# A change to a kernel

A Trainium2 kernel in raw Bass. Each change is traced through the code before it is run; then its result is given, and at the end why.

## The inputs

From the reference program:

~~~python
kernel_name = 'mk_adj_resnorm_d2_adj_r2_6adcec'
_drawn_inputs = setup_inputs
def setup_inputs(seed: int=0):
    np.random.seed(seed)
    _w = jnp.asarray
    def _rec_inputs():
        import jax
        import jax.numpy as jnp
        _gk = jax.random.key(seed)
        x = -0.0002928 + 1 * jax.random.normal(jax.random.fold_in(_gk, 1), (8192, 128), jnp.float32)
        _a = jax.random.bernoulli(jax.random.fold_in(_gk, 2), 0.000488281, (8192, 8192))
        _a = jnp.logical_or(_a, jnp.eye(8192, dtype=bool))
        _af = _a.astype(jnp.float32)
        _af = _af * jax.random.uniform(jax.random.fold_in(_gk, 3), (8192, 8192), jnp.float32, 0.05, 6.10351e-05)
        adj = _af
        return (x, adj)
    x, adj = _rec_inputs()
    def _L0_gnn_setup():
        import jax, jax.numpy as jnp
        import numpy as np
        N_NODES = 8192
        D_FEAT = 128
        key = jax.random.key(seed)
        k1, k2, k3, k4 = jax.random.split(key, 4)
        X = jax.random.normal(k1, (N_NODES, D_FEAT), dtype=jnp.float32)
        A_hat = jax.random.uniform(k2, (N_NODES, N_NODES), dtype=jnp.float32) / N_NODES
        w = jax.random.uniform(k3, (N_NODES,), dtype=jnp.float32)
        W_agg = jax.random.normal(k4, (D_FEAT, D_FEAT), dtype=jnp.float32) / np.sqrt(D_FEAT)
        return {'X': X, 'A_hat': A_hat, 'w': w, 'W_agg': W_agg}
    _L0_gnn_all = _L0_gnn_setup()
    _L0_gnn_in = {k: v for k, v in _L0_gnn_all.items() if k in ('w', 'W_agg')}
    del _L0_gnn_all
    def _L1_gnn_setup():
        import jax, jax.numpy as jnp
        import numpy as np
        N = 8192
        F_IN = 128
        F_OUT = 128
        EPS = 0.0001
        key = jax.random.key(seed)
        k1, k2, k3 = jax.random.split(key, 3)
        features = jax.random.normal(k1, (N, F_IN), dtype=jnp.float32)
        adj = jax.random.uniform(k2, (N, N), dtype=jnp.float32)
        limit = float(np.sqrt(6.0 / (F_IN + F_OUT)))
        weight = jax.random.uniform(k3, (F_IN, F_OUT), dtype=jnp.float32, minval=-limit, maxval=limit)
        return {'features': features, 'adj': adj, 'weight': weight}
    _L1_gnn_all = _L1_gnn_setup()
    _L1_gnn_in = {k: v for k, v in _L1_gnn_all.items() if k in ('weight',)}
    del _L1_gnn_all
    return {'x': x, 'adj': adj, 'L0_gnn_w': _L0_gnn_in['w'], 'L0_gnn_W_agg': _L0_gnn_in['W_agg'], 'L1_gnn_weight': _L1_gnn_in['weight']}
def setup_inputs(seed=0):
    import zlib
    import numpy as np
    out = dict(_drawn_inputs(seed))
    spreads = {}
    factors = {}
    for name, (base, spread) in spreads.items():
        noise = np.random.default_rng([zlib.crc32(name.encode()), seed]).standard_normal(out[name].shape)
        drawn = base * np.exp(spread * noise) if base else spread * noise
        out[name] = jnp.asarray(drawn.astype(out[name].dtype))
    for name, factor in factors.items():
        out[name] = (out[name] * factor).astype(out[name].dtype)
    return out
~~~

## The kernel

This version passes the check below.

~~~python
import numpy as np
import concourse.bass as bass
from concourse import mybir
from contextlib import ExitStack
F32 = mybir.dt.float32
F32R = mybir.dt.float32r
ALU = mybir.AluOpType
ACT = mybir.ActivationFunctionType
AX = mybir.AxisListType
P = 128
N = 8192
D = 128
ROWS = 512
SUB = ROWS // P
NROW = N // ROWS
TILES = 4
Q = P // 4
HALF = ROWS // 2
GROUPS = HALF // Q
SCOLS = 2 * ROWS
NSB = N // SCOLS
KT = N // P
XT = SCOLS // P
LAST_ROW = NROW // 2
LN_EPS = 1e-5
OUT_EPS = 1e-4
def build(nc, x, adj, w, w_agg, weight, out):
    assert NROW * ROWS == N and NSB * SCOLS == N and SCOLS == 2 * ROWS and NROW % 4 == 0
    n_pass1 = NROW * NSB
    partial = nc.dram_tensor("partial", (NROW, P, ROWS), F32, kind="Internal").ap()
    a_rows = adj.rearrange("(r s p) (c k) -> r c p s k", s=SUB // 2, p=P, k=ROWS)
    a_squares = adj.rearrange("(r g i) (q k) -> r q i g k", g=GROUPS, i=Q, k=P)
    x_in_order = x.rearrange("(c u p t) d -> c p u t d", u=2, t=TILES, p=P)
    out_in_order = out.rearrange("(r p t) d -> r p t d", t=TILES, p=P)
    w_in_order = w.rearrange("(r p t) -> p r t", t=TILES, p=P)
    with ExitStack() as ctx:
        def sb(name, shape, dt=F32):
            return ctx.enter_context(nc.sbuf_tensor(name, shape, dt))
        def ps(name, shape):
            return ctx.enter_context(nc.psum_tensor(name, shape, F32))
        def sem(name):
            return ctx.enter_context(nc.semaphore(name))
        x_hi = sb("x_hi", [P, KT, D], F32R)
        x_lo = sb("x_lo", [P, KT, D], F32R)
        z_hi = sb("z_hi", [P, KT, D], F32R)
        z_lo = sb("z_lo", [P, KT, D], F32R)
        x1_last = sb("x1_last", [P, KT])
        raw_p = sb("raw_p", [P, 2, HALF * ROWS // P])
        raw_d = sb("raw_d", [P, 2, HALF * ROWS // P])
        a_hi = sb("a_hi", [P, 2 * TILES, ROWS], F32R)
        a_lo = sb("a_lo", [P, 2 * TILES, ROWS], F32R)
        ident = sb("ident", [P, P])
        zeros = sb("zeros", [P, ROWS], F32R)
        w0 = sb("w0", [P, D])
        w1 = sb("w1", [P, D])
        w1_row = sb("w1_row", [P, D])
        w_in = sb("w_in", [P, NROW, TILES])
        exp_w = sb("exp_w", [P, KT])
        gate = sb("gate", [P, SUB + KT])
        keep = sb("keep", [P, KT])
        minus_half = sb("minus_half", [P, SUB])
        out_eps = sb("out_eps", [P, 1])
        x_in = sb("x_in", [P, 2, XT, D])
        agg = sb("agg", [P, ROWS])
        part_out = sb("part_out", [P, ROWS])
        part_in = sb("part_in", [P, 2, ROWS])
        act_out = sb("act_out", [P, 2, SUB, D])
        inv_sum = sb("inv_sum", [P, SUB])
        v = sb("v", [P, SUB, D])
        sq = sb("sq", [P, SUB, D])
        y = sb("y", [P, SUB, D])
        mean = sb("mean", [P, SUB])
        var = sb("var", [P, SUB])
        rstd = sb("rstd", [P, SUB])
        turned_p = ps("turned_p", [P, TILES, HALF])
        turned_d = ps("turned_d", [P, TILES, HALF])
        acc = ps("acc", [P, 2, ROWS])
        acc_z = ps("acc_z", [P, ROWS])
        sums = acc_z[:, 0:SUB]
        dense = ps("dense", [P, SUB, D])
        p_loaded = [sem(f"p_loaded{h}") for h in range(2)]
        d_loaded = [sem(f"d_loaded{h}") for h in range(2)]
        p_turned = sem("p_turned")
        p_hi = sem("p_hi")
        p_lo = sem("p_lo")
        p_mul = sem("p_mul")
        d_turned = sem("d_turned")
        d_hi = sem("d_hi")
        d_lo = sem("d_lo")
        d_mul = sem("d_mul")
        x_loaded = [sem(f"x_loaded{v}") for v in range(2)]
        x_hi_ready = sem("x_hi_ready")
        x_ready = sem("x_ready")
        w_loaded = sem("w_loaded")
        weights_loaded = sem("weights_loaded")
        weights_ready = sem("weights_ready")
        ident_ready = sem("ident_ready")
        zeros_ready = sem("zeros_ready")
        exp_done = sem("exp_done")
        gate_step = sem("gate_step")
        pool_step = sem("pool_step")
        agg_ready = sem("agg_ready")
        part_ready = sem("part_ready")
        part_stored = sem("part_stored")
        part_loaded = [sem(f"part_loaded{v}") for v in range(2)]
        dense_done = sem("dense_done")
        inv_done = sem("inv_done")
        act_done = sem("act_done")
        act_read = sem("act_read")
        row_out = sem("row_out")
        y_stored = sem("y_stored")
        pool_through = sem("pool_through")
        dve_step = sem("dve_step")
        last_var = sem("last_var")
        last_rstd = sem("last_rstd")
        last_y = sem("last_y")
        last_stored = sem("last_stored")
        def at1(r, c):
            return r * NSB + (NSB - 1) - c
        def at2(a, b, second, c):
            if second:
                return start2(a, b, True) + (NSB - 1 - c)
            return a * (2 * (NSB + 1) - 1) + b * (NSB + 1) + c + n_pass1
        def start2(a, b, second):
            if second:
                return a * (2 * (NSB + 1) - 1) + b * (NSB + 1) + (n_pass1 + NSB)
            return a * (2 * (NSB + 1)) + b * (NSB + 1) + n_pass1
        def multiplied_before(n):
            return n * 2 + 2
        def wide(ap):
            return ap.unsqueeze(2).to_broadcast([P, SUB, D])
        def row_sum(g, step, dst, src):
            half = D // 2
            step(g.tensor_tensor(sq[:, :, 0:half], src[:, :, 0:half], src[:, :, half:D], ALU.add))
            while half > 2:
                half //= 2
                step(g.tensor_tensor(sq[:, :, 0:half], sq[:, :, 0:half],
                                     sq[:, :, half:2 * half], ALU.add))
            step(g.tensor_tensor(dst, sq[:, :, 0], sq[:, :, 1], ALU.add))
        def norm(g, step, dst, inv_root):
            row_sum(g, step, mean[:, :], v)
            step(g.tensor_scalar(mean[:, :], mean[:, :], 1.0 / D, None, ALU.mult))
            step(g.tensor_tensor(v[:, :, :], v[:, :, :], wide(mean[:, :]), ALU.subtract))
            step(g.tensor_tensor(sq[:, :, :], v[:, :, :], v[:, :, :], ALU.mult))
            row_sum(g, step, var[:, :], sq)
            step(g.tensor_scalar(var[:, :], var[:, :], 1.0 / D, LN_EPS, ALU.mult, ALU.add))
            inv_root(step)
            return g.tensor_tensor(dst, v[:, :, :], wide(rstd[:, :]), ALU.mult)
        def restore_x1(g, step, tiles):
            step(g.tensor_tensor(v[:, :, :], z_hi[:, tiles, :].bitcast(F32),
                                 z_lo[:, tiles, :].bitcast(F32), ALU.add))
            step(g.tensor_copy(v[:, :, D - 1], x1_last[:, tiles]))
        def add_relu1(g, step, which):
            step(g.tensor_tensor(sq[:, :, :], act_out[:, which], wide_eps, ALU.add))
            step(g.tensor_tensor(v[:, :, :], v[:, :, :], sq[:, :, :], ALU.add))
        wide_eps = out_eps[:, :].unsqueeze(2).to_broadcast([P, SUB, D])
        block = ctx.enter_context(nc.Block())
        @block.sync
        def _(sp):
            def load_squares(dst, loaded, row, q0):
                for q in range(4):
                    sp.dma_start(dst[q * Q:(q + 1) * Q, :].rearrange("p (g k) -> p g k", k=P),
                                 a_squares[row, q0 + q]).then_inc(loaded, 16)
            def load_p(n, h, r, c):
                sp.dma_start(raw_p[:, h].rearrange("p (s k) -> p s k", k=ROWS),
                             a_rows[r * 2 + h, c * 2 + 1]).then_inc(p_loaded[h], 16)
                sp.sem_inc(p_loaded[h], 48)
            def load(n, r, c, by_dve=False):
                for h in range(2):
                    sp.wait_ge(p_turned, n * 2 + (h + 1))
                    if by_dve:
                        load_squares(raw_p[:, h], p_loaded[h], r * 2 + h, c * XT + TILES)
                    else:
                        load_p(n, h, r, c)
                    sp.wait_ge(d_turned, n * 2 + (h + 1))
                    load_squares(raw_d[:, h], d_loaded[h], r * 2 + h, c * XT)
            with sp.Fori(0, NROW // 2) as a:
                for b in range(2):
                    with sp.Fori(0, NSB) as k:
                        for by_dve in (False, True):
                            with sp.If(k + a > NSB - 1 if by_dve else k + a < NSB):
                                load((a * 2 + b) * NSB + k, a * 2 + b, k * -1 + (NSB - 1), by_dve)
            with sp.Fori(0, NROW // 4) as a:
                for b in range(2):
                    with sp.Fori(a, NSB) as c:
                        load(at2(a, b, False, c), a * 2 + b, c)
                    with sp.Fori(0, a + 1) as j:
                        load(start2(a, b, True) + j, a * -2 + (NROW - 1 - b), j * -1 + (NSB - 1))
            sp.wait_ge(last_y, 1)
            sp.dma_start(out_in_order[LAST_ROW], y[:, :, :]).then_inc(last_stored, 16)
            sp.wait_ge(last_stored, 16)
        @block.tensor
        def _(pe):
            def turn(n, h):
                pe.wait_ge(p_loaded[h], n * 64 + 64)
                for t in range(TILES):
                    for s in range(HALF // P):
                        last = nc.tensor.transpose(
                            turned_p[:, t, s * P:(s + 1) * P],
                            raw_p[:, h, s * ROWS + t:(s + 1) * ROWS:TILES], ident[:, :])
                last.then_inc(p_turned, 1)
            def product(dst, left, right):
                return nc.tensor.matmul(dst, left, right, start=False, stop=False,
                                        skip_group_check=True)
            def piece(dst, hi, lo, c, part, h):
                rows = slice(h * HALF, (h + 1) * HALF)
                for t in range(TILES):
                    stationary, turned = c * XT + part * TILES + t, part * TILES + t
                    product(dst[:, rows], lo[:, stationary, :], a_hi[:, turned, rows])
                    product(dst[:, rows], hi[:, stationary, :], a_hi[:, turned, rows])
                    last = product(dst[:, rows], hi[:, stationary, :], a_lo[:, turned, rows])
                return last
            def multiply(n, c, dst, hi, lo, z_rows=None, next_if=None, between=None):
                for h in range(2):
                    pe.wait_ge(p_lo, n * 2 + (h + 1))
                    if h:
                        if next_if is True:
                            turn(n + 1, 0)
                        elif next_if is not False:
                            with pe.If(next_if):
                                turn(n + 1, 0)
                    elif z_rows is None:
                        turn(n, 1)
                    last_p = piece(dst, hi, lo, c, 1, h)
                    if z_rows is None:
                        last_p.then_inc(p_mul, 1)
                    pe.wait_ge(d_lo, n * 2 + (h + 1))
                    last_d = piece(dst, hi, lo, c, 0, h)
                    if z_rows is None:
                        last_d.then_inc(d_mul, 1)
                    else:
                        pe.wait_ge(row_out, z_rows + 1)
                        piece(acc_z, z_hi, z_lo, c, 1, h).then_inc(p_mul, 1)
                        piece(acc_z, z_hi, z_lo, c, 0, h).then_inc(d_mul, 1)
                    if between and h == 0:
                        between()
            def dense_layer(count, weights):
                pe.wait_ge(agg_ready, count + 2)
                pe.wait_ge(act_done, count)
                pe.wait_ge(weights_ready, 1)
                for t in range(TILES):
                    last = nc.tensor.matmul(dense[:, t, :], agg_tile(t), weights[:, :],
                                            start=True, stop=True)
                return last
            def row_sums(count):
                pe.wait_ge(agg_ready, count + 2)
                for t in range(TILES):
                    nc.tensor.matmul(sums[:, t:t + 1], agg_tile(t), ident[:, D - 1:D],
                                     start=True, stop=True)
            def agg_tile(t):
                return agg[:, t:ROWS:TILES]
            pe.sem_inc(p_turned, 2)
            pe.sem_inc(p_mul, 2)
            pe.sem_inc(d_turned, 2)
            pe.sem_inc(d_mul, 2)
            pe.sem_inc(act_read, 2)
            pe.sem_inc(agg_ready, 2)
            pe.sem_inc(act_done, 1)
            pe.sem_inc(row_out, 1)
            pe.wait_ge(ident_ready, 1)
            pe.wait_ge(zeros_ready, 1)
            turn(0, 0)
            with pe.Fori(0, NROW // 2) as a:
                for b in range(2):
                    r = a * 2 + b
                    for c in reversed(range(NSB)):
                        n = at1(r, c)
                        if c == NSB - 2:
                            pe.wait_ge(part_ready, r)
                            nc.tensor.matmul(acc_z[:, :], zeros[:, 0:P], zeros[:, :],
                                             start=True, stop=True)
                        pe.wait_ge(x_ready, NSB - c)
                        if c == NSB - 1:
                            pe.wait_ge(agg_ready, r + 1)
                            nc.tensor.matmul(acc[:, b, :], zeros[:, 0:P], zeros[:, :],
                                             start=True, stop=True)
                            def finish0():
                                if b:
                                    dense_layer(r, w0).then_inc(dense_done, 1)
                                else:
                                    with pe.If(a > 0):
                                        dense_layer(r, w0).then_inc(dense_done, 1)
                            multiply(n, c, acc[:, b, :], x_hi, x_lo, next_if=a < c, between=finish0)
                            continue
                        with pe.If(a > c):
                            multiply(n, c, acc[:, b, :], x_hi, x_lo, z_rows=2 * c + 2,
                                     next_if=c == 0)
                        with pe.If(a < c + 1):
                            multiply(n, c, acc[:, b, :], x_hi, x_lo,
                                     next_if=True if c == 0 else a < c)
            dense_layer(NROW, w0).then_inc(dense_done, 1)
            def finish2(count):
                row_sums(count)
                dense_layer(count, w1).then_inc(dense_done, 1)
            def block2(a, b, second):
                before = a * 4 + (NROW + 2 * b + second)
                def finish():
                    if b or second:
                        finish2(before)
                    else:
                        with pe.If(a > 0):
                            finish2(before)
                def superblock(c):
                    pe.wait_ge(row_out, min(2 * c + 3, NROW + 1))
                    def between():
                        if c == (NSB - 1 if second else 0):
                            finish()
                        elif not second and c < NROW // 4:
                            with pe.If(a > c - 1):
                                finish()
                    end = second and b and c == NSB - NROW // 4
                    multiply(at2(a, b, second, c), c, acc[:, second, :], z_hi, z_lo,
                             next_if=(a < NROW // 4 - 1) if end else True, between=between)
                pe.wait_ge(agg_ready, before + 1)
                nc.tensor.matmul(acc[:, second, :], zeros[:, 0:P], zeros[:, :], start=True, stop=True)
                for c in reversed(range(NSB)) if second else range(NSB):
                    if (c == NSB - 1) if second else (c >= NROW // 4 - 1):
                        superblock(c)
                    elif second and c < NSB - NROW // 4:
                        continue
                    else:
                        with pe.If(c + a > NSB - 2 if second else a < c + 1):
                            superblock(c)
            with pe.Fori(0, NROW // 4) as a:
                for b in range(2):
                    for second in (0, 1):
                        block2(a, b, second)
            finish2(2 * NROW)
        @block.scalar
        def _(act):
            def load_x(k):
                act.dma_start(x_in[:, k % 2].rearrange("p (u t) d -> p u t d", u=2),
                              x_in_order[NSB - 1 - k]).then_inc(x_loaded[k % 2], 16)
            load_x(0)
            def high_x(k):
                act.wait_ge(x_loaded[k % 2], 16 * (k // 2 + 1))
                nc.scalar.activation(x_hi[:, (NSB - 1 - k) * XT:(NSB - k) * XT, :], x_in[:, k % 2],
                                     ACT.Copy).then_inc(x_hi_ready, 1)
            def high(n, h):
                rows = slice(h * HALF, (h + 1) * HALF)
                act.wait_ge(p_turned, n * 2 + (h + 3))
                act.wait_ge(p_mul, n * 2 + (h + 1))
                nc.scalar.activation(a_hi[:, TILES:, rows], turned_p[:, :, :], ACT.Copy
                                     ).then_inc(p_hi, 1)
                act.wait_ge(d_turned, n * 2 + (h + 3))
                act.wait_ge(d_mul, n * 2 + (h + 1))
                nc.scalar.activation(a_hi[:, 0:TILES, rows], turned_d[:, :, :], ACT.Copy
                                     ).then_inc(d_hi, 1)
            def aggregate(nxt, b):
                act.wait_ge(d_mul, multiplied_before(nxt * NSB))
                nc.scalar.activation(agg[:, :], acc[:, b, :], ACT.Copy
                                     ).then_inc(agg_ready, 1)
            def relu0(nxt, b):
                act.wait_ge(dense_done, nxt)
                act.wait_ge(act_read, nxt)
                act.wait_ge(gate_step, 3)
                for s in range(SUB):
                    last = nc.scalar.activation(act_out[:, b, s, :], dense[:, s, :], ACT.Relu,
                                                scale=gate[:, bass.ds(nxt * SUB + s, 1)])
                last.then_inc(act_done, 1)
            def relu1(n2, second):
                act.wait_ge(dense_done, n2 + NROW)
                act.wait_ge(inv_done, n2)
                act.wait_ge(act_read, n2 + NROW)
                for s in range(SUB):
                    last = nc.scalar.activation(act_out[:, second, s, :], dense[:, s, :], ACT.Relu,
                                                scale=inv_sum[:, s:s + 1])
                last.then_inc(act_done, 1)
            def first_row_block():
                high_x(0)
                load_x(1)
                act.dma_start(w_in[:, :, :], w_in_order).then_inc(w_loaded, 16)
                act.dma_start(w0[:, :], w_agg).then_inc(weights_loaded, 16)
                act.dma_start(w1[:, :], weight).then_inc(weights_loaded, 16)
                act.dma_start(w1_row[:, :], weight[D - 1:D, :].to_broadcast([P, D])
                              ).then_inc(weights_loaded, 16)
                for k in range(NSB):
                    high(k, 0)
                    if k + 1 < NSB:
                        high_x(k + 1)
                    high(k, 1)
                    if k + 2 < NSB:
                        act.wait_ge(x_ready, k + 1)
                        load_x(k + 2)
                act.wait_ge(w_loaded, 16)
                nc.scalar.activation(exp_w[:, :], w_in[:, :, :].rearrange("p r t -> p (r t)"), ACT.Exp,
                                     scale=-1.0).then_inc(exp_done, 1)
            def row_block(r, b):
                high(r * NSB, 0)
                aggregate(r, 1 - b)
                high(r * NSB, 1)
                relu0(r, 1 - b)
                with act.Fori(1, NSB) as k:
                    for h in range(2):
                        high(r * NSB + k, h)
            first_row_block()
            row_block(1, 1)
            with act.Fori(1, NROW // 2) as a:
                for b in range(2):
                    row_block(a * 2 + b, b)
            aggregate(NROW, 1)
            relu0(NROW, 1)
            with act.Fori(0, NROW // 4) as a:
                for b in range(2):
                    for second in (0, 1):
                        before = a * 4 + (2 * b + second)
                        left = a + 1 if second else NSB - a
                        with act.Fori(0, left) as j:
                            for h in range(2):
                                high(start2(a, b, second) + j, h)
                            with act.If(j < 1):
                                if b or second:
                                    relu1(before, 1 - second)
                                else:
                                    with act.If(a > 0):
                                        relu1(before, 1)
            relu1(NROW, 1)
        @block.vector
        def _(dve):
            nc.vector.memset(zeros[:, :].bitcast(F32), 0.0).then_inc(zeros_ready, 1)
            def gates():
                dve.wait_ge(exp_done, 1)
                nc.vector.tensor_scalar(exp_w[:, :], exp_w[:, :], 1.0, None, ALU.add
                                        ).then_inc(gate_step, 1)
                dve.wait_ge(gate_step, 1)
                nc.vector.reciprocal(gate[:, SUB:], exp_w[:, :]).then_inc(gate_step, 1)
                dve.wait_ge(gate_step, 2)
                nc.vector.tensor_scalar(keep[:, :], gate[:, SUB:], -1.0, 2.0, ALU.mult, ALU.add
                                        ).then_inc(gate_step, 1)
            def turn(turned, raw):
                return nc.vector.transpose(
                    turned[:, :, :].rearrange("p t (g i) -> p t g i", g=GROUPS),
                    raw.rearrange("p (g i t) -> p t g i", g=GROUPS, t=TILES))
            def low(n, h, by_dve=None):
                rows = slice(h * HALF, (h + 1) * HALF)
                if by_dve is not None:
                    with dve.If(by_dve):
                        dve.wait_ge(p_loaded[h], n * 64 + 64)
                        dve.wait_ge(p_lo, n * 2 + h)
                        turn(turned_p, raw_p[:, h]).then_inc(p_turned, 1)
                dve.wait_ge(d_loaded[h], n * 64 + 64)
                dve.wait_ge(d_lo, n * 2 + h)
                turn(turned_d, raw_d[:, h]).then_inc(d_turned, 1)
                dve.wait_ge(p_hi, n * 2 + (h + 1))
                nc.vector.tensor_tensor(a_lo[:, TILES:, rows], turned_p[:, :, :],
                                        a_hi[:, TILES:, rows].bitcast(F32), ALU.subtract
                                        ).then_inc(p_lo, 1)
                dve.wait_ge(d_hi, n * 2 + (h + 1))
                nc.vector.tensor_tensor(a_lo[:, 0:TILES, rows], turned_d[:, :, :],
                                        a_hi[:, 0:TILES, rows].bitcast(F32), ALU.subtract
                                        ).then_inc(d_lo, 1)
            def save_part(nxt):
                dve.wait_ge(d_mul, multiplied_before(nxt * NSB))
                dve.wait_ge(row_out, nxt)
                nc.vector.tensor_copy(part_out[:, :], acc_z[:, :]).then_inc(part_ready, 1)
            with dve.Fori(0, NROW // 2) as a:
                for b in range(2):
                    r = a * 2 + b
                    low(r * NSB, 0)
                    if b:
                        save_part(r)
                    else:
                        with dve.If(a > 0):
                            save_part(r)
                    low(r * NSB, 1)
                    with dve.Fori(1, NSB) as k:
                        for h in range(2):
                            low(r * NSB + k, h, k + a > NSB - 1)
                    if not b:
                        with dve.If(a < 1):
                            gates()
            save_part(NROW)
            def aggregate(count, nxt, which):
                dve.wait_ge(d_mul, multiplied_before(nxt))
                dve.wait_ge(part_loaded[which], count)
                nc.vector.tensor_tensor(agg[:, :], acc[:, which, :], part_in[:, which, :], ALU.add).then_inc(agg_ready, 1)
            def inverse(n2):
                dve.wait_ge(dense_done, n2 + NROW)
                nc.vector.reciprocal(inv_sum[:, :], sums).then_inc(inv_done, 1)
            with dve.Fori(0, NROW // 4) as a:
                for b in range(2):
                    for second in (0, 1):
                        before = a * 4 + (2 * b + second)
                        left = a + 1 if second else NSB - a
                        begin = start2(a, b, second)
                        def previous(what, *args):
                            if b or second:
                                what(*args)
                            else:
                                with dve.If(a > 0):
                                    what(*args)
                        with dve.Fori(0, left) as j:
                            low(begin + j, 0)
                            with dve.If(j < 1):
                                previous(aggregate, a * 32 + 16 * (b + second), begin,
                                         1 - second)
                            low(begin + j, 1)
                            with dve.If(j < 1):
                                previous(inverse, before)
            aggregate(NROW * 8, n_pass1 + NROW // 2 * (NSB + 1), 1)
            inverse(NROW)
            count = [0]
            def step(ins):
                count[0] += 1
                ins.then_inc(dve_step, 1)
                dve.wait_ge(dve_step, count[0])
            tiles = slice(LAST_ROW * SUB, (LAST_ROW + 1) * SUB)
            dve.wait_ge(pool_through, 1)
            restore_x1(nc.vector, step, tiles)
            dve.wait_ge(act_done, 2 * NROW + 1)
            add_relu1(nc.vector, step, 1)
            def root_by_pool(step):
                dve.sem_inc(last_var, 1)
                dve.wait_ge(last_rstd, 1)
            norm(nc.vector, step, y[:, :, :], root_by_pool).then_inc(last_y, 1)
        @block.gpsimd
        def _(pool):
            g = nc.gpsimd
            g.memset(ident[:, :], 0.0).then_inc(pool_step, 1)
            pool.wait_ge(pool_step, 1)
            g.affine_select(out=ident[:, :], in_=ident[:, :], compare_op=ALU.not_equal, fill=1.0,
                            base=0, pattern=[[-1, P]], channel_multiplier=1).then_inc(ident_ready, 1)
            g.memset(minus_half[:, :], -0.5).then_inc(pool_step, 1)
            g.memset(out_eps[:, :], OUT_EPS).then_inc(pool_step, 1)
            for k in range(NSB):
                tiles = slice((NSB - 1 - k) * XT, (NSB - k) * XT)
                pool.wait_ge(x_hi_ready, k + 1)
                g.tensor_tensor(x_lo[:, tiles, :], x_in[:, k % 2], x_hi[:, tiles, :].bitcast(F32),
                                ALU.subtract).then_inc(x_ready, 1)
            pool.wait_ge(weights_loaded, 48)
            g.tensor_tensor(w1[:, :], w1[:, :], w1_row[:, :], ALU.subtract).then_inc(weights_ready, 1)
            pool.wait_ge(gate_step, 3)
            pool.wait_ge(pool_step, 3)
            def inv_root(step):
                step(g.tensor_tensor(rstd[:, :], var[:, :], minus_half[:, :], ALU.pow))
            def counter():
                pool.sem_clear(pool_step)
                count = [0]
                def step(ins):
                    count[0] += 1
                    ins.then_inc(pool_step, 1)
                    pool.wait_ge(pool_step, count[0])
                return step, count
            def row_block0(r, b):
                step, count = counter()
                tiles = bass.ds(r * SUB, SUB)
                pool.wait_ge(part_ready, r + 1)
                pool.dma_start(partial[r], part_out[:, :]).then_inc(part_stored, 16)
                step(g.tensor_tensor(v[:, :, :], x_hi[:, tiles, :].bitcast(F32),
                                     x_lo[:, tiles, :].bitcast(F32), ALU.add))
                step(g.tensor_tensor(v[:, :, :], v[:, :, :], wide(keep[:, tiles]), ALU.mult))
                pool.wait_ge(act_done, r + 2)
                step(g.tensor_tensor(v[:, :, :], v[:, :, :], act_out[:, b], ALU.add))
                pool.sem_inc(act_read, 1)
                step(norm(g, step, y[:, :, :], inv_root))
                step(g.tensor_copy(x1_last[:, tiles], y[:, :, D - 1]))
                step(g.memset(y[:, :, D - 1:D], 1.0))
                step(g.tensor_tensor(z_hi[:, tiles, :], y[:, :, :],
                                     zeros[:, :].bitcast(F32).rearrange("p (t d) -> p t d", t=SUB),
                                     ALU.add))
                pool.wait_ge(part_stored, r * 16 + 16)
                g.tensor_tensor(z_lo[:, tiles, :], y[:, :, :], z_hi[:, tiles, :].bitcast(F32),
                                ALU.subtract).then_inc(row_out, 1)
            pool.wait_ge(zeros_ready, 1)
            with pool.Fori(0, NROW // 2) as a:
                for b in range(2):
                    row_block0(a * 2 + b, b)
            def load_part(r, which):
                pool.dma_start(part_in[:, which, :], partial[r]).then_inc(part_loaded[which], 16)
            def row_block1(a, b, second):
                r = a * -2 + (NROW - 1 - b) if second else a * 2 + b
                step, count = counter()
                restore_x1(g, step, bass.ds(r * SUB, SUB))
                pool.wait_ge(act_done, a * 4 + (NROW + 2 + 2 * b + second))
                add_relu1(g, step, second)
                pool.sem_inc(act_read, 1)
                pool.wait_ge(y_stored, a * 64 + 16 * (2 * b + second))
                step(norm(g, step, y[:, :, :], inv_root))
                pool.dma_start(out_in_order[r], y[:, :, :]).then_inc(y_stored, 16)
            pool.wait_ge(part_stored, NROW * 16)
            load_part(0, 0)
            load_part(NROW - 1, 1)
            with pool.Fori(0, NROW // 4) as a:
                for b in range(2):
                    for second in (0, 1):
                        pool.wait_ge(agg_ready, a * 4 + (NROW + 3 + 2 * b + second))
                        load_part(a * -2 + (NROW - 2 - b) if second else a * 2 + (b + 1), second)
                        if second and b:
                            with pool.If(a < NROW // 4 - 1):
                                row_block1(a, b, second)
                        else:
                            row_block1(a, b, second)
            pool.wait_ge(y_stored, 16 * (NROW - 1))
            pool.sem_inc(pool_through, 1)
            pool.wait_ge(last_var, 1)
            g.tensor_tensor(rstd[:, :], var[:, :], minus_half[:, :], ALU.pow).then_inc(last_rstd, 1)
            for loaded in part_loaded:
                pool.wait_ge(loaded, (NROW // 2 + 1) * 16)
_INS = ["x", "adj", "L0_gnn_w", "L0_gnn_W_agg", "L1_gnn_weight"]
def kernel(**inputs):
    import concourse.bacc as bacc
    from concourse.bass_utils import run_bass_kernel_spmd
    nc = bacc.Bacc("TRN2", target_bir_lowering=False, num_devices=1)
    arrays, args = {}, []
    for name in _INS:
        a = np.ascontiguousarray(inputs[name])
        arrays[name] = a
        args.append(nc.dram_tensor(name, a.shape, mybir.dt.from_np(a.dtype), kind="ExternalInput").ap())
    out = nc.dram_tensor("y_out", (N, D), F32, kind="ExternalOutput").ap()
    build(nc, *args, out)
    return run_bass_kernel_spmd(nc, [arrays], core_ids=[0]).results[0]["y_out"]
~~~

## The check

Each version is built for the chip and then run in the instruction-level simulator with its race detector on. The run must end, and the outputs must be finite and agree with the reference within bounds. A version can fail by a data race, a semaphore race, a deadlock, NaN or inf, wrong values, a read of memory that it has not written, or a refusal by the build. The simulator fills memory that was never written with NaN and refuses most reads of bytes that still belong to an earlier tile.

## Change 1, to the kernel above

~~~diff
--- before.py
+++ after.py
@@ -50,6 +50,7 @@
         a_hi = sb("a_hi", [P, 2 * TILES, ROWS], F32R)
         a_lo = sb("a_lo", [P, 2 * TILES, ROWS], F32R)
         ident = sb("ident", [P, P])
+        minus_ident = sb("minus_ident", [P, P], F32R)
         zeros = sb("zeros", [P, ROWS], F32R)
         w0 = sb("w0", [P, D])
         w1 = sb("w1", [P, D])
@@ -61,9 +62,9 @@
         minus_half = sb("minus_half", [P, SUB])
         out_eps = sb("out_eps", [P, 1])
         x_in = sb("x_in", [P, 2, XT, D])
+        part_in = x_in[:, 0].rearrange("p (w s) d -> p w (s d)", w=2)
         agg = sb("agg", [P, ROWS])
         part_out = sb("part_out", [P, ROWS])
-        part_in = sb("part_in", [P, 2, ROWS])
         act_out = sb("act_out", [P, 2, SUB, D])
         inv_sum = sb("inv_sum", [P, SUB])
         v = sb("v", [P, SUB, D])
@@ -86,6 +87,7 @@
         p_mul = sem("p_mul")
         d_turned = sem("d_turned")
         d_hi = sem("d_hi")
+        d_less_hi = sem("d_less_hi")
         d_lo = sem("d_lo")
         d_mul = sem("d_mul")
         x_loaded = [sem(f"x_loaded{v}") for v in range(2)]
@@ -212,6 +214,12 @@
                 return last
             def multiply(n, c, dst, hi, lo, z_rows=None, next_if=None, between=None):
                 for h in range(2):
+                    if z_rows is None:
+                        pe.wait_ge(d_hi, n * 2 + (h + 1))
+                        product(turned_d[:, TILES - 1, :], minus_ident[:, :],
+                                a_hi[:, TILES - 1, h * HALF:(h + 1) * HALF]).then_inc(d_less_hi, 1)
+                    else:
+                        pe.sem_inc(d_less_hi, 1)
                     pe.wait_ge(p_lo, n * 2 + (h + 1))
                     if h:
                         if next_if is True:
@@ -224,7 +232,7 @@
                     last_p = piece(dst, hi, lo, c, 1, h)
                     if z_rows is None:
                         last_p.then_inc(p_mul, 1)
-                    pe.wait_ge(d_lo, n * 2 + (h + 1))
+                    pe.wait_ge(d_lo, n * 4 + (2 * h + 4))
                     last_d = piece(dst, hi, lo, c, 0, h)
                     if z_rows is None:
                         last_d.then_inc(d_mul, 1)
@@ -258,7 +266,9 @@
             pe.sem_inc(act_done, 1)
             pe.sem_inc(row_out, 1)
             pe.wait_ge(ident_ready, 1)
-            pe.wait_ge(zeros_ready, 1)
+            pe.wait_ge(zeros_ready, 2)
+            nc.tensor.matmul(turned_d[:, TILES - 1, :], zeros[:, 0:P], zeros[:, 0:HALF],
+                             start=True, stop=True).then_inc(d_lo, 2)
             turn(0, 0)
             with pe.Fori(0, NROW // 2) as a:
                 for b in range(2):
@@ -336,7 +346,7 @@
                 act.wait_ge(x_loaded[k % 2], 16 * (k // 2 + 1))
                 nc.scalar.activation(x_hi[:, (NSB - 1 - k) * XT:(NSB - k) * XT, :], x_in[:, k % 2],
                                      ACT.Copy).then_inc(x_hi_ready, 1)
-            def high(n, h):
+            def high(n, h, by_pe=None):
                 rows = slice(h * HALF, (h + 1) * HALF)
                 act.wait_ge(p_turned, n * 2 + (h + 3))
                 act.wait_ge(p_mul, n * 2 + (h + 1))
@@ -346,6 +356,15 @@
                 act.wait_ge(d_mul, n * 2 + (h + 1))
                 nc.scalar.activation(a_hi[:, 0:TILES, rows], turned_d[:, :, :], ACT.Copy
                                      ).then_inc(d_hi, 1)
+                def last_low():
+                    act.wait_ge(d_less_hi, n * 2 + (h + 1))
+                    nc.scalar.activation(a_lo[:, TILES - 1, rows], turned_d[:, TILES - 1, :],
+                                         ACT.Copy).then_inc(d_lo, 1)
+                if by_pe is None:
+                    last_low()
+                else:
+                    with act.If(by_pe):
+                        last_low()
             def aggregate(nxt, b):
                 act.wait_ge(d_mul, multiplied_before(nxt * NSB))
                 nc.scalar.activation(agg[:, :], acc[:, b, :], ACT.Copy
@@ -385,19 +404,19 @@
                 act.wait_ge(w_loaded, 16)
                 nc.scalar.activation(exp_w[:, :], w_in[:, :, :].rearrange("p r t -> p (r t)"), ACT.Exp,
                                      scale=-1.0).then_inc(exp_done, 1)
-            def row_block(r, b):
+            def row_block(r, b, a=None):
                 high(r * NSB, 0)
                 aggregate(r, 1 - b)
                 high(r * NSB, 1)
                 relu0(r, 1 - b)
                 with act.Fori(1, NSB) as k:
                     for h in range(2):
-                        high(r * NSB + k, h)
+                        high(r * NSB + k, h, None if a is None else k + a < NSB)
             first_row_block()
             row_block(1, 1)
             with act.Fori(1, NROW // 2) as a:
                 for b in range(2):
-                    row_block(a * 2 + b, b)
+                    row_block(a * 2 + b, b, a)
             aggregate(NROW, 1)
             relu0(NROW, 1)
             with act.Fori(0, NROW // 4) as a:
@@ -418,6 +437,9 @@
         @block.vector
         def _(dve):
             nc.vector.memset(zeros[:, :].bitcast(F32), 0.0).then_inc(zeros_ready, 1)
+            dve.wait_ge(ident_ready, 1)
+            nc.vector.tensor_scalar(minus_ident[:, :], ident[:, :], -1.0, None, ALU.mult
+                                    ).then_inc(zeros_ready, 1)
             def gates():
                 dve.wait_ge(exp_done, 1)
                 nc.vector.tensor_scalar(exp_w[:, :], exp_w[:, :], 1.0, None, ALU.add
@@ -431,7 +453,7 @@
                 return nc.vector.transpose(
                     turned[:, :, :].rearrange("p t (g i) -> p t g i", g=GROUPS),
                     raw.rearrange("p (g i t) -> p t g i", g=GROUPS, t=TILES))
-            def low(n, h, by_dve=None):
+            def low(n, h, by_dve=None, by_pe=None):
                 rows = slice(h * HALF, (h + 1) * HALF)
                 if by_dve is not None:
                     with dve.If(by_dve):
@@ -439,16 +461,24 @@
                         dve.wait_ge(p_lo, n * 2 + h)
                         turn(turned_p, raw_p[:, h]).then_inc(p_turned, 1)
                 dve.wait_ge(d_loaded[h], n * 64 + 64)
-                dve.wait_ge(d_lo, n * 2 + h)
+                dve.wait_ge(d_lo, n * 4 + (2 * h + 2))
                 turn(turned_d, raw_d[:, h]).then_inc(d_turned, 1)
                 dve.wait_ge(p_hi, n * 2 + (h + 1))
                 nc.vector.tensor_tensor(a_lo[:, TILES:, rows], turned_p[:, :, :],
                                         a_hi[:, TILES:, rows].bitcast(F32), ALU.subtract
                                         ).then_inc(p_lo, 1)
+                if by_dve is not None:
+                    with dve.If(by_dve):
+                        low_d(n, h, rows, TILES, 2)
+                    with dve.If(by_pe):
+                        low_d(n, h, rows, TILES - 1, 1)
+                else:
+                    low_d(n, h, rows, TILES - 1, 1)
+            def low_d(n, h, rows, tiles, count):
                 dve.wait_ge(d_hi, n * 2 + (h + 1))
-                nc.vector.tensor_tensor(a_lo[:, 0:TILES, rows], turned_d[:, :, :],
-                                        a_hi[:, 0:TILES, rows].bitcast(F32), ALU.subtract
-                                        ).then_inc(d_lo, 1)
+                nc.vector.tensor_tensor(a_lo[:, 0:tiles, rows], turned_d[:, 0:tiles, :],
+                                        a_hi[:, 0:tiles, rows].bitcast(F32), ALU.subtract
+                                        ).then_inc(d_lo, count)
             def save_part(nxt):
                 dve.wait_ge(d_mul, multiplied_before(nxt * NSB))
                 dve.wait_ge(row_out, nxt)
@@ -465,7 +495,7 @@
                     low(r * NSB, 1)
                     with dve.Fori(1, NSB) as k:
                         for h in range(2):
-                            low(r * NSB + k, h, k + a > NSB - 1)
+                            low(r * NSB + k, h, k + a > NSB - 1, k + a < NSB)
                     if not b:
                         with dve.If(a < 1):
                             gates()
~~~

### Trace

1. The hunks, in order.
- New `minus_ident`, SBUF [128,128] F32R.
- `part_in` becomes a view of `x_in[:, 0]`; its own tensor is dropped.
- New semaphore `d_less_hi`.
- `multiply`: when `z_rows is None`, PE adds `-a_hi[:, 3]` onto `turned_d[:, 3, :]`; otherwise a bare `sem_inc`.
- PE's `d_lo` wait becomes `4n + 2h + 4`.
- PE prologue: `zeros_ready >= 2`, a zero matmul into `turned_d[:, 3, :]`, `d_lo += 2`.
- ScalarE `high`: `last_low` copies `turned_d[:, 3, :]` to `a_lo[:, 3]`, `d_lo += 1`; `row_block` passes `k + a < NSB`.
- VectorE writes `minus_ident`, `zeros_ready += 1`.
- VectorE `low`: `d_lo` wait becomes `4n + 2h + 2`; `low_d` covers 3 tiles (+1) or 4 tiles (+2).

2. Constants and banks. NROW = 16, NSB = 8, TILES = 4, HALF = 256, XT = 8. `turned_d` is [128, 4, 256] fp32, 1 KiB per tile and 4 KiB per partition. `turned_p` is also 4 KiB, a whole number of banks, so with a bank-aligned start tiles 0 and 1 of `turned_d` fill one 2 KiB bank and tiles 2 and 3 fill the next. PSUM use is unchanged: 2 + 2 + 2 + 1 + 1 = 8 banks. SBUF gains 512 B and loses 4 KiB per partition.

3. `part_in`. `x_in[:, 0]` is 8 × 128 = 1024 floats, viewed as [128, 2, 512], the old shape. Can `load_part` overwrite bytes still being read? The readers of `x_in` are `high_x` (ScalarE) and the GpSimd `x_lo` subtraction. GpSimd reaches `load_part` after `pool.wait_ge(act_done, r + 2)` for r = 15, which follows PE's dense layer, which follows `pe.wait_ge(x_ready, NSB - c)` up to 8. `x_ready` = 8 comes from the last subtraction, itself behind `x_hi_ready` = 8. That chain of waits orders the reuse.

4. `minus_ident` and `zeros_ready`. VectorE waits `ident_ready >= 1`, reads `ident`, writes all of `minus_ident`, and raises `zeros_ready` to 2. PE waits for 2 before any use, and 2 needs both increments. GpSimd keeps `pool.wait_ge(zeros_ready, 1)`. Can the second increment meet it? Only if the `tensor_scalar` completed before the memset. The Trainium skill, "PSUM — Partial Sum Buffer", states that the VectorE queue is strict FIFO; it does not state completion order there. This remains a minor candidate for a semaphore race.

5. Do the three engines choose the same branch? With k = 7 − c, PE uses `z_rows` when c < 7 and a > c, that is k ≥ 1 and k + a > 7. VectorE's `by_dve` is `k + a > NSB - 1` for k ≥ 1. ScalarE skips `last_low` when `k + a < NSB` is false. For rows 0 and 1, a = 0, `by_pe` is None, and k + 0 < 8 always holds. In pass 2 all three take the PE path. At a = 4: k = 3 gives 7, PE path everywhere; k = 4 gives 8, DVE path everywhere. At a = 7, k = 7: DVE path. The branches agree.

6. Counts. Let m = 2n + h. `d_less_hi` rises by 1 per half on either path, so `act.wait_ge(d_less_hi, m + 1)` is reachable. `d_lo` starts at 2 and rises by 2 per half (1 + 1, or 2), reaching 2m + 4 after half m. PE waits 4n + 2h + 4 = 2m + 4: m = 0 needs 4, m = 1 needs 6. VectorE's transpose waits 2m + 2, the total after half m − 1; for m = 0 that is the prologue matmul. Both contributions for half m + 1 sit behind that transpose, so an even value cannot be filled early.

7. Deadlock? For m = 0: PE `turn(0, 0)` gives `p_turned` = 3; VectorE turns, `d_turned` = 3; ScalarE gives `p_hi` = 1 and `d_hi` = 1; PE's product gives `d_less_hi` = 1; ScalarE `last_low` and VectorE `low_d` give `d_lo` = 4. PE's new wait `d_hi >= m + 1` needs `p_turned >= m + 3`. For h = 1, `turn(n, 1)` was issued in h = 0, before the wait. For h = 0, `turn(n, 0)` was issued in the previous multiply or, for n = 0, in the PE prologue. It also needs `p_mul` and `d_mul` ≥ m + 1, given by half m − 1, earlier in PE's stream. No cycle forms.

8. Value of the new product. `product` has `start=False`, so it adds only where the written-bits are set. The prologue matmul with `start=True` clears the bits of the second bank and sets those of tile 3's columns on all 128 partitions. No other `start=True` matmul targets `turned_d`, and VectorE's transposes leave the bits alone, as the Trainium skill, "PSUM — Partial Sum Buffer", states. The product therefore adds `-a_hi` onto the transposed data, giving the low part. Both operands are F32R in SBUF, and the output is 256 fp32 columns, inside one bank. `last_low` reads PSUM on ScalarE and writes F32R, like the `a_hi` copy above it.

9. Byte-level order on tile 3. Transpose (VectorE), `d_turned`, ScalarE copy, `d_hi`, PE product, `d_less_hi`, `last_low`, `d_lo`, next transpose. The write to `a_lo[:, 3, rows]` follows `act.wait_ge(d_mul, m + 1)`, so older PE reads are over. Every link has its wait.

10. Bank-level order. On the PE path, `low_d(n, h, rows, TILES - 1, 1)` reads `turned_d[:, 0:3, :]`, which includes tile 2, in the second bank. Its only wait is `dve.wait_ge(d_hi, n * 2 + (h + 1))`. PE's product writes tile 3, same bank, all four quadrants, and its only wait is `pe.wait_ge(d_hi, n * 2 + (h + 1))`. At n = 0, h = 0 both are released by `d_hi` = 1. Is either ordered behind the other?
- VectorE never waits on `d_less_hi`.
- PE's `p_lo` wait comes after the product and concerns the instruction before `low_d`.
- PE's `d_lo >= 4` wait also comes after the product.
- `last_low` reads tile 3 after `d_less_hi >= 1` only, so it is unordered against VectorE's read of tile 2 as well.

The Trainium skill, "PSUM — Partial Sum Buffer", states that two engines on one bank and quadrant collide even at disjoint columns and even read against read. Before the change, ScalarE's and VectorE's accesses to `turned_d` were chained by `d_turned`, `d_hi` and `d_lo`; the new split breaks that chain within one bank.

11. Weighing. Space, shapes, counts, branch agreement and accumulation all close. The unordered pair of step 10, PE's write of tile 3 against VectorE's read of tile 2, exists on every schedule from the first half-block, with ScalarE's read as a second such pair. The `zeros_ready >= 1` wait of step 4 is only possible and is reached later. The accesses touch disjoint bytes, so a pass would need the detector to ignore bank sharing, but the check counts bank conflicts as races. The forecast is a data race by PSUM bank conflict.

Verdict before the run: it fails with a data race (chance of passing: 30 in 100).

### Result

The version failed with a data race.

~~~text
PsumBankConflict: PSUM bank conflict (core 0): PE WRITE(turned_d) and the earlier DVE READ(turned_d) both use PSUM bank 3, partitions 0-31, and nothing orders them: the earlier instruction is DVE instruction #5 and engine PE is only synchronized with DVE instructions through #3.
Prior Instruction I-7874 : DVE TensorTensor wait:S[d_hi]>=R[DVE_tmp_7869] out=[dt.float32r@a_lo_set:[[4096, 128], [512, 3], [1, 256]]] in=[dt.float32@turned_d_set:[[1024, 128], [1, 768]], dt.float32@a_hi_set:[[4096, 128], [512, 3], [1, 256]]] op=AluOpType.subtract  update:S[d_lo]++1
Current Instruction I-1080 :  PE Matmult wait:S[d_hi]>=R[PE_tmp_1077] out=[dt.float32@turned_d_set+768:[[1024, 128], [1, 256]]] in=[dt.float32r@a_hi_set+1536:[[4096, 128], [1, 256]], dt.float32r@minus_ident_set:[[128, 128], [1, 128]]] start_tensor_calc=False stop_tensor_calc=False tile_size=(128, 128) tile_position=(0, 0)  update:S[d_less_hi]++1
~~~

## Trying a fix

Step 10 found it: I-7874 is `low_d` reading 768 columns of `turned_d`, I-1080 the product at +768, both in bank 3. Waiting on `d_less_hi` would still leave `last_low` unordered against `low_d`, so the split must fall between banks: tiles 0-1 for VectorE, tiles 2-3 for PE and ScalarE.

~~~diff
--- before.py
+++ after.py
@@ -217,6 +217,8 @@
                     if z_rows is None:
                         pe.wait_ge(d_hi, n * 2 + (h + 1))
-                        product(turned_d[:, TILES - 1, :], minus_ident[:, :],
-                                a_hi[:, TILES - 1, h * HALF:(h + 1) * HALF]).then_inc(d_less_hi, 1)
+                        for t in range(TILES // 2, TILES):
+                            less_hi = product(turned_d[:, t, :], minus_ident[:, :],
+                                              a_hi[:, t, h * HALF:(h + 1) * HALF])
+                        less_hi.then_inc(d_less_hi, 1)
                     else:
                         pe.sem_inc(d_less_hi, 1)
@@ -268,6 +270,6 @@
             pe.wait_ge(ident_ready, 1)
             pe.wait_ge(zeros_ready, 2)
-            nc.tensor.matmul(turned_d[:, TILES - 1, :], zeros[:, 0:P], zeros[:, 0:HALF],
-                             start=True, stop=True).then_inc(d_lo, 2)
+            nc.tensor.matmul(turned_d[:, TILES // 2:TILES, :].rearrange("p t k -> p (t k)"),
+                             zeros[:, 0:P], zeros[:, :], start=True, stop=True).then_inc(d_lo, 2)
             turn(0, 0)
             with pe.Fori(0, NROW // 2) as a:
@@ -359,5 +361,6 @@
                 def last_low():
                     act.wait_ge(d_less_hi, n * 2 + (h + 1))
-                    nc.scalar.activation(a_lo[:, TILES - 1, rows], turned_d[:, TILES - 1, :],
+                    nc.scalar.activation(a_lo[:, TILES // 2:TILES, rows],
+                                         turned_d[:, TILES // 2:TILES, :],
                                          ACT.Copy).then_inc(d_lo, 1)
                 if by_pe is None:
@@ -472,7 +475,7 @@
                         low_d(n, h, rows, TILES, 2)
                     with dve.If(by_pe):
-                        low_d(n, h, rows, TILES - 1, 1)
+                        low_d(n, h, rows, TILES // 2, 1)
                 else:
-                    low_d(n, h, rows, TILES - 1, 1)
+                    low_d(n, h, rows, TILES // 2, 1)
             def low_d(n, h, rows, tiles, count):
                 dve.wait_ge(d_hi, n * 2 + (h + 1))
~~~

`low_d` then reads only bank 2 on the PE path, while the products and `last_low` stay in bank 3, ordered by `d_less_hi`. Semaphore totals are unchanged. One 512-column zero matmul sets the written-bits of both tiles; two with `start=True` would clear each other's. The risk left is a second race hidden so far, perhaps in the `part_in` reuse, but its chain of waits holds. Chance of passing: 85 in 100.

The patched version passed the check.

The run confirms that a split at the bank boundary clears the conflict; the patched version was not run on a chip. The patch cures the fault and keeps VectorE's read free to overlap the products and `last_low`. It gives up the three-to-one split: tile 2 moves to PE and ScalarE. One forecast phrase is wrong: "two with `start=True` would clear each other's"; only the later clears the earlier's. Nor must the split fall between banks: `low_d` could instead have waited for `last_low`'s increment of `d_lo`, which would order it behind the product and `last_low` (not run). No hunk was tested alone.

## Why change 1 failed

The rule is the one that step 10 took from the page on PSUM: two engines need an order per bank and quadrant, even on disjoint columns.

In the original kernel VectorE read all four tiles, but PE never touched `turned_d`, and `d_hi` ordered that read behind ScalarE's.

A chip would be harmed when the two overlap: that page reports status 1004 and wrong data for colliding reads (not run).

The trace in hindsight. Step 10 decided it, naming the exact pair and their shared `d_hi` wait. Step 2 assumed a bank-aligned start for `turned_d`; the message agrees with it, placing offset 768 in bank 3. The result settles step 11's doubt: the detector reports bank sharing on disjoint bytes. Step 7 is off by one half: `p_mul` and `d_mul` start at 2 and rise by 1 per half, so m + 1 is already reached by half m − 2, not half m − 1; its finding that no cycle forms stands.

The second pair of step 10, `last_low` against VectorE's read of tile 2, was not reported, and the patched version does not have it, since that VectorE read stops at tile 1 there.

Step 4's candidate is no race. An increment that a wait did not count is safe when it is ordered after the increments that the wait did count, and VectorE issues the memset's increment ahead of the `tensor_scalar`'s. `pool.wait_ge(zeros_ready, 1)` stands unchanged in the patched version, and the checker accepts it; that settles nothing about the chip.

To carry over. When a change splits work on one PSUM tensor between engines, convert the split to 2 KiB banks. If two engines' slices share a bank and quadrant, check that one waits on the other's completion, directly or through a chain of waits, not merely that both wait on the same earlier increment.
